# A change to a kernel

A Trainium2 kernel in raw Bass. Each change is traced through the code before it is run; then its result is given, and at the end why.

## The inputs

From the reference program:

~~~python
kernel_name = 'mk_decoder_preln_d1_seqx_r8_90e990'
~~~

The reference program's inputs, by name, type and shape:

~~~text
x: float32 [1, 1024, 128]
ctx_1024: float32 [1, 6404, 128]
L0_attn_down_w: float32 [128, 64]
L0_attn_down_b: float32 [64]
L0_attn_up_w: float32 [64, 128]
L0_attn_up_b: float32 [128]
L0_attn_norm1_w: float32 [64]
L0_attn_norm2_w: float32 [128]
L0_attn_qkv1_w: float32 [32, 96]
L0_attn_qkv1_b: float32 [96]
L0_attn_proj1_w: float32 [32, 32]
L0_attn_proj1_b: float32 [32]
L0_attn_rpb1: float32 [19, 8]
L0_attn_qkv2_w: float32 [32, 96]
L0_attn_qkv2_b: float32 [96]
L0_attn_proj2_w: float32 [32, 32]
L0_attn_proj2_b: float32 [32]
L0_attn_rpb2: float32 [39, 8]
L0_attn_ffn_w1: float32 [128, 256]
L0_attn_ffn_b1: float32 [256]
L0_attn_ffn_w2: float32 [256, 128]
L0_attn_ffn_b2: float32 [128]
L0_xattn_Wq: float32 [128, 128]
L0_ffn_router_w: float32 [128, 8]
L0_ffn_router_b: float32 [8]
L0_ffn_sw1: float32 [128, 256]
L0_ffn_sb1: float32 [256]
L0_ffn_sw2: float32 [256, 128]
L0_ffn_sb2: float32 [128]
L0_ffn_rw1: float32 [8, 128, 256]
L0_ffn_rb1: float32 [8, 256]
L0_ffn_rw2: float32 [8, 256, 128]
L0_ffn_rb2: float32 [8, 128]
~~~

## The kernel

This version passes the check below. Parts that the changes do not touch are left out, as marked.

~~~python
from contextlib import ExitStack
import concourse.bass as bass
from concourse import mybir
F32 = mybir.dt.float32
BF16 = mybir.dt.bfloat16
ALU = mybir.AluOpType
ACT = mybir.ActivationFunctionType
AX = mybir.AxisListType
P = 128
T = 1024
D = 128
NT = T // P
HALVES = 2
TH = NT // HALVES
CH = T // HALVES
DI = 64
C = DI // 2
HD = 4
HID = 256
NC = HID // P
# ... lines 21 to 24 left out
BRANCHES = (dict(w=10, groups=2, windows=(52, 51)), dict(w=20, groups=4, windows=(27, 25)))
# ... lines 26 to 34 left out
V_N2, V_B1, V_UPB, V_PB, V_N1, V_EB1 = 0, 1, 3, 4, 5, 7
NV = V_EB1 + EX * NC
R_DB, R_B2, R_RB = 0, DI, DI + D
NR = R_RB + E
def spread(ap, axis, n):
    ap = ap.unsqueeze(axis)
    shape = list(ap.shape)
    shape[axis] = n
    return ap.broadcast_to(shape)
def decoder_layer(nc, x, x_t, ctx_t, wq, wq_t, down_w, centre, identity, causal, up_w, proj_t, qkv_w,
                  bias10, bias20, fold, ffn_w1, ffn_w2, router_w, tri, cols, rows, moe_w1, moe_w2, moe_b2, out):
    with ExitStack() as stack:
        def sb(name, shape, dt=F32):
            return stack.enter_context(nc.sbuf_tensor(name, shape, dt))
        def sem(name):
            return stack.enter_context(nc.semaphore(name))
        ps = stack.enter_context(nc.psum_tensor("ps", [P, 8, 512], F32))
# ... lines 52 to 54 left out
        wq_sb = sb("wq_sb", [P, D])
# ... lines 56 to 58 left out
        ident = sb("ident", [P, P])
        causal_sb = sb("causal_sb", [P, P])
        up_sb = sb("up_sb", [C, 2, D])
        upb_sb = sb("upb_sb", [DI, D])
        projT_sb = sb("projT_sb", [C, 2, P])
# ... lines 64 to 69 left out
        cols_sb = sb("cols_sb", [P, NV])
# ... lines 71 to 74 left out
        elems = [b["w"] * b["nh"] * b["w"] for b in BRANCHES]
        relb = [[sb(f"relb{b['w']}_{h}", [P, n]) for h in range(2)] for b, n in zip(BRANCHES, elems)]
# ... lines 77 to 80 left out
        pu = [sb(f"pu{b['w']}", [P, 4, D]) for b in BRANCHES]
        out_bias = sb("out_bias", [P, 1])
        st = sb("st", [P, NT, 6])
        mv = sb("mv", [P, NT, 2])
        rstd0 = sb("rstd0", [P, NT])
        xn = sb("xn", [P, NT, D])
        xs = sb("xs", [P, NT, D])
        xi = sb("xi", [P, NT, DI])
        xi2 = sb("xi2", [P, NT, DI])
        ss = sb("ss", [P, NT])
# ... lines 91 to 100 stand in the diff
        xp = [sb(f"xp_{h}", [P, TH, D]) for h in range(2)]
        sq = [sb(f"sq_{h}", [P, TH, D]) for h in range(2)]
# ... lines 103 to 105 left out
        ffn_hid = [sb(f"ffn_hid_{h}", [P, NC, CH]) for h in range(2)]
# ... lines 107 to 113 left out
        kT = sb("kT", [P, T])
        gT = sb("gT", [P, T])
        v_sb = sb("v_sb", [P, NT, D])
        pr = sb("pr", [P, 2, T])
        prT = sb("prT", [P, 2, T])
# ... lines 119 to 125 stand in the diff
        lsum = [sb(f"lsum_{h}", [P, TH]) for h in range(2)]
        gt = [sb(f"gt_{h}", [P, TH, E * E]) for h in range(2)]
        eq = [sb(f"eq_{h}", [P, TH, E * E]) for h in range(2)]
# ... lines 129 to 134 stand in the diff
        ld_vec = sem("ld_vec")
        ld_proj = sem("ld_proj")
        ld_ctx = sem("ld_ctx")
        ld_qkvw = sem("ld_qkvw")
        ld_bias = sem("ld_bias")
# ... lines 140 to 146 left out
        win_clear = sem("win_clear")
        casts = sem("casts")
        relb_ready = sem("relb_ready")
        setup_ps = sem("setup_ps")
        downc_ready = sem("downc_ready")
        pu_ready = sem("pu_ready")
        out_bias_ready = sem("out_bias_ready")
# ... lines 154 to 160 left out
        xn_ready = sem("xn_ready")
        win_ps = [sem("win10_ps"), sem("win20_ps")]
# ... lines 163 to 168 stand in the diff
        ot_ps = [sem("ot10_ps"), sem("ot20_ps")]
        ot_ready = [sem("ot10_ready"), sem("ot20_ready")]
# ... lines 171 to 182 left out
        ffn_h_ready = sem("ffn_h_ready")
# ... lines 184 to 191 left out
        k_ready = sem("k_ready")
        g_ps = sem("g_ps")
        g_ready = sem("g_ready")
        v_ps = sem("v_ps")
        v_ready = sem("v_ready")
# ... lines 197 to 206 left out
        xf_ready = sem("xf_ready")
# ... lines 208 to 216 left out
        acc_start = sem("acc_start")
        moe_h_ps = sem("moe_h_ps")
        moe_h_ready = sem("moe_h_ready")
        moe_ps = sem("moe_ps")
        moe_taken = sem("moe_taken")
# ... lines 222 to 227 stand in the diff
            if t < 4:
                return [("act" if t % 2 else "dve", 0, t + 1)]
            return [("dve", 0, 4), ("act", 4, t + 1)]
        def pT_count(t, engine):
            return sum(e == engine for u in range(t + 1) for e, _, _ in pT_parts(u))
# ... lines 233 to 239 left out
        def _(sp):
            sp.dma_start(xT_sb[:], x_t).then_inc(ld_xT, 16)
            sp.dma_start(rows_sb[:], rows.partition_broadcast(P)).then_inc(ld_vec, 16)
            sp.dma_start(cols_sb[:], cols).then_inc(ld_vec, 16)
            sp.dma_start(ident[:], identity).then_inc(ld_vec, 16)
# ... lines 245 to 247 left out
            sp.dma_start(wq_sb[:], wq).then_inc(ld_ctx, 16)
            sp.dma_start(projT_sb[:], proj_t).then_inc(ld_proj, 16)
            sp.dma_start(up_sb[:], up_w.rearrange("(b c) n -> c b n", b=2)).then_inc(ld_proj, 16)
            sp.dma_start(upb_sb[:], up_w).then_inc(ld_proj, 16)
            sp.dma_start(relb[1][1][:], bias20).then_inc(ld_bias, 16)
            sp.dma_start(relb[0][1][:], bias10).then_inc(ld_bias, 16)
# ... lines 254 to 263 left out
            for h in range(HALVES):
                for t in range(TH):
                    sp.wait_ge(moe_taken, (h * EX + EX - 1) * TH + t + 1)
                    sp.dma_start(out_v[:, h * TH + t, :], acc[:, h * TH + t, :]).then_inc(stored, 16)
            sp.wait_ge(stored, 16 * NT)
        @block.gpsimd
        def _(pool):
            steps = [0]
            def step(ins):
                steps[0] += 1
                ins.then_inc(pool_step, 1)
            def settle():
                pool.wait_ge(pool_step, steps[0])
# ... lines 277 to 290 left out
            for b in (1, 0):
# ... lines 292 to 295 left out
                for g in range(br["groups"]):
                    p = g * br["slots"]
                    v = relb[b][0][p:p + 1, :].rearrange("p (i h j) -> p i h j", i=w, h=br["nh"])
                    pool.tensor_scalar_add(v[:, 0:s, :, s:w], v[:, 0:s, :, s:w], -100.0).then_inc(relb_ready, 1)
                    parts += 1
                    pool.wait_ge(relb_ready, parts)
                    pool.tensor_scalar_add(v[:, s:w, :, 0:s], v[:, s:w, :, 0:s], -100.0).then_inc(relb_ready, 1)
                    parts += 1
                    pool.wait_ge(relb_ready, parts)
# ... lines 305 to 310 left out
            pool.tensor_copy(ident16[:], ident[:]).then_inc(casts, 1)
            pool.tensor_copy(causal16[:], causal_sb[:]).then_inc(casts, 1)
            for h in range(HALVES):
# ... lines 314 to 318 left out
                pool.tensor_tensor(xs[:, hs, :], xs[:, hs, :],
                                   spread(rows_sb[:, R_B2:R_B2 + D], 1, TH), ALU.add).then_inc(xs_ready, 1)
# ... lines 321 to 324 left out
        def window_part(b, h):
            a, z = BRANCHES[b]["first"]
            cut = BRANCHES[b]["windows"][0] * BRANCHES[b]["w"] - a
            src = ps[0:C, 2 + 2 * b:4 + 2 * b, :].rearrange("p a n -> p (a n)")
            if h == 0:
                return winT[b][0:C, a:a + cut], src[:, 0:cut]
            return winT[b][0:C, XCOLS + z + cut:XCOLS + z + T], src[:, cut:T]
        @block.scalar
        def _(act):
            act.dma_start(down_sb[:], down_w).then_inc(ld_down, 16)
            act.dma_start(centre_sb[:], centre).then_inc(ld_down, 16)
            act.dma_start(x_sb[:], x.rearrange("o (t p) d -> (o p) t d", p=P)).then_inc(ld_x, 16)
# ... lines 337 to 345 stand in the diff
            window_cols(1, 1)
            window_cols(0, 0)
            window_cols(0, 1)
            def qkv_copy(b, h):
                br = BRANCHES[b]
                act.wait_ge(qkv_ps[b], h + 1)
                src = ps[:, qkv_bank(b, h), 0:br["w"] * br["cols"]].rearrange("p (i n) -> p i n", i=br["w"])
                act.activation(qkv[b][h][:], src, ACT.Copy).then_inc(qkv_act[b], 1)
            qkv_copy(1, 0)
            qkv_copy(0, 0)
            act.wait_ge(k_ps, 1)
            act.activation(kT[:].rearrange("p (a n) -> p a n", a=2), ps[:, 6:8, :], ACT.Copy).then_inc(k_ready, 1)
            act.wait_ge(setup_ps, 2)
            act.wait_ge(cleared, 2)
# ... lines 360 to 376 stand in the diff
                act.activation(sc[b][:], sc[b][:], ACT.Exp).then_inc(exp_ready[b], 1)
            def ot_copy(b, h):
                act.wait_ge(ot_ps[b], h + 1)
                if h:
                    act.wait_ge(xc_ps[b], h)
                act.activation(ot[b][:], ps[:, bank(h, 1 - b), 0:ot[b].shape[1]], ACT.Copy).then_inc(ot_ready[b], 1)
            def xc20_copy(h):
# ... lines 384 to 387 left out
                for a in range(2):
                    src = ps[:, bank(h, 2 + a), :].rearrange("p (i c s) -> p i c s", i=2, s=br["slots"])
                    src = src[:, :, 0:br["chunks"], 0:n]
                    dst = xcT[:, at:at + n * br["w"]].rearrange("p (s c i) -> p i c s", c=br["chunks"], i=4)
                    act.activation(dst[:, 2 * a:2 * a + 2], src, ACT.Identity,
                                   bias=out_bias[:, 0:1]).then_inc(xc20_ready, 1)
            def hT_copy(h):
                act.wait_ge(hT_ps, h + 1)
                act.activation(hT[h][:], ps[:, bank(h, 3), :], ACT.Copy,
                               scale=cols_sb[:, V_N2:V_N2 + 1]).then_inc(hT_ready, 1)
            def ffn_gelu(h):
                for c in range(NC):
                    act.wait_ge(ffn_h_ps, h * NC + c + 1)
                    act.activation(ffn_hid[h][:, c, :], ps[:, bank(h, c), :], ACT.Gelu,
                                   bias=cols_sb[:, V_B1 + c:V_B1 + c + 1]).then_inc(ffn_h_ready, 1)
            def xlT_copy(h):
                act.wait_ge(xlT_ps, h + 1)
                act.activation(xlT[h][:], ps[:, bank(h, 3), :], ACT.Copy).then_inc(xlT_ready, 1)
            def softmax(t):
                act.wait_ge(max_ready, t + 1)
                if t >= 2:
                    act.wait_ge(pT_ps, parts_before(t - 1))
                n = P * (t + 1)
                act.activation(pr[:, t % 2, 0:n], score_banks(t)[:, 0:n], ACT.Exp, bias=nmx[:, t:t + 1],
                               accum_out=den[:, t:t + 1]).then_inc(p_ready, 1)
            def pT_copy(t):
                for n, (engine, a, z) in enumerate(pT_parts(t)):
                    if engine == "act":
                        act.wait_ge(pT_ps, parts_before(t) + n + 1)
                        if t >= 2:
                            act.wait_ge(pv_ps, t - 1)
                        act.activation(prT[:, t % 2, a * P:z * P], ps[:, bank(t // TH, 2), 0:(z - a) * P],
                                       ACT.Copy).then_inc(pT_act, 1)
            def xfT_copy(h):
                act.wait_ge(xfT_ps, h + 1)
                act.activation(xfT[h][:], ps[:, bank(h, 2), :], ACT.Copy).then_inc(xfT_ready, 1)
# ... lines 424 to 426 left out
            def wT_copy(h):
                act.wait_ge(wT_ps, h + 1)
                act.activation(wT[h][:], ps[0:EX, bank(h, 2), :], ACT.Copy).then_inc(wT_ready, 1)
            def moe_gelu(h, e):
                k = h * EX + e
                for c in range(NC):
                    act.wait_ge(moe_h_ps, k * NC + c + 1)
                    if k >= 2:
                        act.wait_ge(moe_ps, k - 1)
# ... lines 436 to 452 stand in the diff
            pT_copy(1)
# ... lines 454 to 486 stand in the diff
            for e in range(EX):
                moe_gelu(1, e)
        @block.vector
        def _(dve):
            steps = [0]
            def step(ins):
                steps[0] += 1
                ins.then_inc(dve_step, 1)
            def settle():
                dve.wait_ge(dve_step, steps[0])
            for b in (1, 0):
# ... lines 498 to 501 left out
                dve.memset(winT[b][0:C, XCOLS + z + T:2 * XCOLS], 0.0).then_inc(win_clear, 1)
                dve.memset(winT[b][C:C + 1, :], 1.0).then_inc(win_clear, 1)
# ... lines 504 to 512 left out
            dve.tensor_tensor(xi[:], ps[:, 1, :].rearrange("p (t n) -> p t n", t=NT),
                              spread(rstd0[:], 2, DI), ALU.mult).then_inc(xi_taken, 1)
# ... lines 515 to 519 left out
            dve.tensor_reduce(ss[:], xi2[:], AX.X, ALU.add).then_inc(ss_ready, 1)
            dve.wait_ge(stats0, NT)
            for t in range(NT):
                step(dve.tensor_scalar(xn[:, t, :], x_sb[:, t, :], mv[:, t, 0:1], rstd0[:, t:t + 1],
                                       ALU.subtract, ALU.mult))
# ... lines 525 to 531 stand in the diff
            def heads(ap, nh, d):
                return ap.rearrange("p i (h d) -> p i h d", d=HD)[:, :, :, d]
# ... lines 534 to 581 stand in the diff
                    dve.wait_ge(ot_ps[b], h)
# ... lines 583 to 589 stand in the diff
                br = BRANCHES[0]
                dve.wait_ge(xc_ps[0], h + 1)
# ... lines 592 to 594 left out
                for a in range(2):
                    chunks = br["chunks"] - a
                    src = ps[:, bank(h, a), :].rearrange("p (i c s) -> p i c s", i=2, s=br["slots"])
                    dst = xcT[:, at:at + (n + 1) * br["w"]]
                    for i in range(2):
                        j = 2 * a + i
                        d = dst[:, j:j + n * br["w"]].rearrange("p (s k) -> p k s", k=br["w"])[:, 0:4 * chunks - 3:4, :]
                        dve.tensor_tensor(d, src[:, i, 0:chunks, 0:n], d, ALU.add).then_inc(xc_ready, 1)
            def xp_squares(h):
                hs = slice(h * TH, (h + 1) * TH)
                dve.wait_ge(xc_tok_ps, h + 1)
                dve.tensor_tensor(xp[h][:], ps[:, bank(h, 2), :].rearrange("p (t d) -> p t d", t=TH), xn[:, hs, :],
                                  ALU.add).then_inc(xp_ready, 1)
                dve.wait_ge(xp_ready, h + 1)
                step(dve.tensor_tensor(sq[h][:], xp[h][:], xp[h][:], ALU.mult))
                settle()
                dve.tensor_reduce(ss2[h][:], sq[h][:], AX.X, ALU.add).then_inc(ss2_ready, 1)
            def xp_norm(h):
                dve.wait_ge(rstd2_ready, h + 1)
                dve.tensor_tensor(sq[h][:], xp[h][:], spread(rstd2[h][:], 2, D), ALU.mult).then_inc(h_ready, 1)
# ... lines 615 to 620 left out
            def layernorm(src, h, stats, rstd_ready, ready):
                dve.wait_ge(stats, TH * (h + 1))
                dve.wait_ge(rstd_ready, h + 1)
                for t in range(TH):
                    dve.tensor_scalar(xl[h][:, t, :], src[:, t, :], mv2[h][:, t, 0:1], rstd3[h][:, t:t + 1],
                                      ALU.subtract, ALU.mult).then_inc(ready, 1)
            def x1_moments(h):
                dve.wait_ge(ffn_ps, h + 1)
                dve.wait_ge(xs_ready, h + 1)
                dve.tensor_tensor(x1[h][:], ps[:, bank(h, 2), :].rearrange("p (t d) -> p t d", t=TH),
                                  xs[:, h * TH:(h + 1) * TH, :], ALU.add).then_inc(x1_ready, 1)
                dve.wait_ge(x1_ready, h + 1)
                moments(x1[h], h, stats2)
            def x1_norm(h):
                layernorm(x1[h], h, stats2, rstd3_ready, xl_ready)
            def row_max(t):
                dve.wait_ge(s_ps, t + 1)
                dve.tensor_reduce(nmx[:, t:t + 1], score_banks(t)[:, 0:P * (t + 1)], AX.X, ALU.max,
                                  negate=True).then_inc(max_ready, 1)
            def pT_copy(t):
                for n, (engine, a, z) in enumerate(pT_parts(t)):
                    if engine == "dve":
                        dve.wait_ge(pT_ps, parts_before(t) + n + 1)
                        if t >= 2:
                            dve.wait_ge(pv_ps, t - 1)
                        dve.tensor_copy(prT[:, t % 2, a * P:z * P],
                                        ps[:, bank(t // TH, 2), 0:(z - a) * P]).then_inc(pT_dve, 1)
            def x2_tile(t):
                h = t // TH
                dve.wait_ge(p_ready, t + 1)
                step(dve.reciprocal(rden[:, t:t + 1], den[:, t:t + 1]))
                settle()
                dve.wait_ge(pv_ps, t + 1)
                dve.scalar_tensor_tensor(x2[h][:, t % TH, :], ps[:, bank(h, 3), 0:D], rden[:, t:t + 1],
                                         x1[h][:, t % TH, :], ALU.mult, ALU.add).then_inc(x2_ready, 1)
# ... lines 656 to 660 left out
            def router_logits(h):
# ... lines 662 to 667 left out
                dve.tensor_tensor(lg[h][:], lg[h][:], spread(lmx[h][:], 2, E), ALU.subtract).then_inc(lg_ready, 1)
            def router(h):
# ... lines 670 to 682 left out
                step(dve.tensor_tensor(gt[h][:], gt[h][:], eq[h][:], ALU.add))
                settle()
                step(dve.tensor_reduce(eq[h][:, :, 0:E], gt[h][:].rearrange("p t (e f) -> p t e f", e=E), AX.X, ALU.add))
                settle()
                dve.scalar_tensor_tensor(wts[h][:, :, 0:E], eq[h][:, :, 0:E], 2.0, lg[h][:], ALU.is_lt, ALU.mult)\
# ... lines 688 to 695 stand in the diff
                    dve.wait_ge(wts_ready, h + 1)
                    dve.wait_ge(acc_start, h + 1)
# ... lines 698 to 700 left out
                for t in range(TH):
                    g = h * TH + t
# ... lines 703 to 771 stand in the diff
            router(1)
            acc_begin(1)
            for e in range(EX):
                moe_add(1, e)
        @block.tensor
        def _(pe):
            def mm(dst, lhs, rhs, start=True, stop=True):
                return pe.matmul(dst, lhs, rhs, start=start, stop=stop)
            pe.wait_ge(ld_down, 32)
            mm(ps[:, 7, 0:DI], centre_sb[:], down_sb[:]).then_inc(setup_ps, 1)
# ... lines 782 to 795 left out
            def qkv_rows(b, h):
                br = BRANCHES[b]
                pe.wait_ge(win_ready[b], h + 1)
# ... lines 799 to 801 left out
                for i in range(br["w"]):
                    for g in range(br["groups"]):
                        last = mm(ps[g * s:(g + 1) * s, qkv_bank(b, h), i * n:(i + 1) * n], cols[:, i, :],
                                  qkvw_sb[:, b, g * n:(g + 1) * n])
                last.then_inc(qkv_ps[b], 1)
            pe.wait_ge(xin_ready, 1)
            pe.wait_ge(ld_vec, 48)
# ... lines 809 to 842 stand in the diff
                    last = mm(ps[:, bank(h, 1 - b), c * s:(c + 1) * s],
                              ox[b][:, 4 * c:4 * c + 4, :].rearrange("p i c -> p (i c)"), fold_ap)
                last.then_inc(ot_ps[b], 1)
            def out_project(b, h):
# ... lines 847 to 858 stand in the diff
                    last = mm(ps[:, at + i // 2, (i % 2) * 256:(i % 2) * 256 + cols], pu[b][:, i, :], ot[b][:, 0:cols])
                last.then_inc(xc_ps[b], 1)
            def to_tokens(h):
                pe.wait_ge(xc_ready, 4 * (h + 1))
                pe.wait_ge(xc20_ready, 2 * (h + 1))
                for t in range(TH):
                    at = MARGIN + (h * TH + t) * P
                    last = pe.transpose(ps[:, bank(h, 2), t * P:(t + 1) * P], xcT[:, at:at + P], ident[:])
                last.then_inc(xc_tok_ps, 1)
            def h_columns(h):
                pe.wait_ge(h_ready, h + 1)
                for t in range(TH):
                    last = pe.transpose(ps[:, bank(h, 3), t * P:(t + 1) * P], sq[h][:, t, :], ident[:])
                last.then_inc(hT_ps, 1)
            def ffn_hidden(h):
                pe.wait_ge(hT_ready, h + 1)
                for c in range(NC):
                    mm(ps[:, bank(h, c), :], ffn_w1_sb[:, c * P:(c + 1) * P], hT[h][:]).then_inc(ffn_h_ps, 1)
            def ffn_output(h):
                pe.wait_ge(xp_ready, h + 1)
                pe.wait_ge(ffn_h_ready, NC * (h + 1))
                for t in range(TH):
                    for c in range(NC):
                        last = mm(ps[:, bank(h, 2), t * D:(t + 1) * D], ffn_hid[h][:, c, t * P:(t + 1) * P],
                                  ffn_w2_sb[:, c, :], start=(c == 0), stop=(c == NC - 1))
                last.then_inc(ffn_ps, 1)
            def xl_columns(h):
                pe.wait_ge(xl_ready, TH * (h + 1))
                for t in range(TH):
                    last = pe.transpose(ps[:, bank(h, 3), t * P:(t + 1) * P], xl[h][:, t, :], ident[:])
                last.then_inc(xlT_ps, 1)
            def scores(t):
                h = t // TH
                if t % TH == 0:
# ... lines 893 to 899 stand in the diff
                    pe.wait_ge(p_ready, t - back + 1)
                q = xlT[h][:, (t % TH) * P:(t % TH + 1) * P]
                for a in range(t // 4 + 1):
                    n = min(512, P * (t + 1) - a * 512)
                    dst = score_banks(t)[:, a * 512:a * 512 + n]
# ... lines 905 to 915 left out
            def p_columns(t, n):
# ... lines 917 to 921 left out
                for k in range(a, z):
                    last = pe.transpose(ps[:, bank(t // TH, 2), (k - a) * P:(k - a + 1) * P],
                                        pr[:, t % 2, k * P:(k + 1) * P], ident[:])
# ... lines 925 to 932 stand in the diff
                    last = mm(ps[:, bank(t // TH, 3), 0:D], prT[:, t % 2, k * P:(k + 1) * P], v_sb[:, k, :],
                              start=(k == 0), stop=(k == t))
                last.then_inc(pv_ps, 1)
            def xf_columns(h):
                pe.wait_ge(xf_ready, TH * (h + 1))
# ... lines 938 to 957 left out
            def hidden(h, e):
                k = h * EX + e
                if k == 0:
                    pe.wait_ge(ld_moe, 48)
                    pe.wait_ge(p_ready, TH)
                for c in range(NC):
                    if k:
                        pe.wait_ge(moe_h_ready, NC * (k - 1) + c + 1)
                    mm(ps[:, c, :], moe_w1_sb[:, e, c * P:(c + 1) * P], xfT[h][:]).then_inc(moe_h_ps, 1)
            def output(h, e):
                k = h * EX + e
                pe.wait_ge(moe_h_ready, NC * (k + 1))
                if k == 0:
                    pe.wait_ge(wT_ready, 1)
                elif k == 1:
                    pe.wait_ge(acc_start, 1)
                else:
                    pe.wait_ge(moe_taken, TH * (k - 1))
                for t in range(TH):
                    for c in range(NC):
# ... lines 978 to 1045 stand in the diff
            weight_rows(1)
            expert_bias(1)
            for e in range(EX):
                if e + 1 < EX:
                    hidden(1, e + 1)
# ... lines 1051 to 1112 left out
~~~

## The check

Each version is built for the chip and then run in the instruction-level simulator with its race detector on. The run must end, and the outputs must be finite and agree with the reference within bounds. A version can fail by a data race, a semaphore race, a deadlock, NaN or inf, wrong values, a read of memory that it has not written, or a refusal by the build. The simulator fills memory that was never written with NaN and refuses most reads of bytes that still belong to an earlier tile. The race detector takes semaphore waits and drains, with what follows from them, as order. Queue order serves between TensorE's matmuls and transposes, except in the row-tile case below; on another engine it does not order a compute instruction's write after an earlier compute instruction's read, whatever the distance. It also counts as data races, when nothing orders them, two engines on one PSUM bank and 32-partition quadrant, reads included; two matmuls from different row tiles of one tiling mode into one bank and quadrant; and two Pool instructions in which different Q7 cores both read or both write the same 16 partitions, the cores being counted from each operand's start partition. A wait on an engine's compute instruction covers its earlier compute instructions. Most reads of SBUF or PSUM bytes last written under another tensor's name are refused, padding included.

## Change 1, to the kernel above

~~~diff
--- before.py
+++ after.py
@@ -91,10 +91,11 @@
         rstd1 = sb("rstd1", [P, NT])
         winT = [sb(f"winT{b['w']}", [C + 1, HALVES * XCOLS]) for b in BRANCHES]
         qkv = [[sb(f"qkv{b['w']}_{h}", [P, b["w"], b["cols"]]) for h in range(2)] for b in BRANCHES]
-        prod = sb("prod", [P, HD, elems[1]])
+        prod = [sb(f"prod{b['w']}", [P, HD, n]) for b, n in zip(BRANCHES, elems)]
+        half_ident = sb("half_ident", [P, P])
         sc = [sb(f"sc{b['w']}", [P, n]) for b, n in zip(BRANCHES, elems)]
         stat = [sb(f"stat{b['w']}", [P, 3, b["w"] * b["nh"]]) for b in BRANCHES]
-        ou = [sb(f"ou{b['w']}", [P, HD, b["w"] * b["nh"]]) for b in BRANCHES]
+        ou = sb("ou", [P, HD, BRANCHES[0]["w"] * BRANCHES[0]["nh"]])
         ox = [sb(f"ox{b['w']}", [P, 4 * b["chunks"], C]) for b in BRANCHES]
         ot = [sb(f"ot{b['w']}", [P, b["chunks"] * b["slots"]]) for b in BRANCHES]
         xcT = sb("xcT", [P, 1100])
@@ -119,7 +120,6 @@
         nmx = sb("nmx", [P, NT])
         den = sb("den", [P, NT])
         rden = sb("rden", [P, NT])
-        x2 = [sb(f"x2_{h}", [P, TH, D]) for h in range(2)]
         xfT = [sb(f"xfT_{h}", [P, CH]) for h in range(2)]
         lg = [sb(f"lg_{h}", [P, TH, E]) for h in range(2)]
         lmx = [sb(f"lmx_{h}", [P, TH]) for h in range(2)]
@@ -129,6 +129,7 @@
         wts = [sb(f"wts_{h}", [P, TH, EX]) for h in range(2)]
         wT = [sb(f"wT_{h}", [EX, CH]) for h in range(2)]
         acc = sb("acc", [P, NT, D])
+        x2 = [acc[:, h * TH:(h + 1) * TH, :] for h in range(2)]
         ld_down = sem("ld_down")
         ld_xT = sem("ld_xT")
         ld_x = sem("ld_x")
@@ -163,6 +164,11 @@
         win_ready = [sem("win10_ready"), sem("win20_ready")]
         qkv_ps = [sem("qkv10_ps"), sem("qkv20_ps")]
         qkv_act = [sem("qkv10_act"), sem("qkv20_act")]
+        half_ready = sem("half_ready")
+        qk_ready = [sem("qk10_ready"), sem("qk20_ready")]
+        qk_ps = [sem("qk10_ps"), sem("qk20_ps")]
+        wv_ready = [sem("wv10_ready"), sem("wv20_ready")]
+        wv_ps = [sem("wv10_ps"), sem("wv20_ps")]
         sc_ready = [sem("sc10_ready"), sem("sc20_ready")]
         exp_ready = [sem("exp10_ready"), sem("exp20_ready")]
         ox_ready = [sem("ox10_ready"), sem("ox20_ready")]
@@ -222,6 +228,18 @@
         block = stack.enter_context(nc.Block())
         def qkv_bank(b, h):
             return 4 * h + 1 - b
+        def window_sum(b, h):
+            if b == 0:
+                return ps[:, 4 * h + 1:4 * h + 2, 0:400]
+            return ps[:, 4 * h + 2:4 * h + 4, 0:400]
+        def window_out(b, h):
+            return ps[:, 4 * h + 1 - b, 0:HD * BRANCHES[b]["w"] * BRANCHES[b]["nh"]]
+        def qk_parts(h):
+            return 2 if h == 0 else HD
+        def values_on_pe(b, h):
+            return b == 1 or h == 1
+        def wv_before(b, h):
+            return sum(values_on_pe(b, u) for u in range(h + 1))
         def bank(h, n):
             return 4 * h + n
         def pT_parts(t):
@@ -337,9 +355,10 @@
             act.wait_ge(setup_ps, 1)
             act.activation(downc[:], ps[:, 7, 0:DI], ACT.Copy).then_inc(downc_ready, 1)
             act.wait_ge(ld_vec, 48)
+            act.activation(half_ident[:], ident[:], ACT.Copy, scale=0.5).then_inc(half_ready, 1)
             def window_cols(b, h):
                 act.wait_ge(win_ps[b], 1)
-                act.wait_ge(win_clear, 5)
+                act.wait_ge(win_clear, 4)
                 dst, src = window_part(b, h)
                 act.activation(dst, src, ACT.Copy, scale=cols_sb[0:C, V_N1 + b:V_N1 + b + 1]).then_inc(win_ready[b], 1)
             act.wait_ge(win_ready[1], 1)
@@ -360,17 +379,16 @@
             for b in range(2):
                 for g in range(4):
                     r = slice(32 * g, 32 * g + 32)
-                    act.activation(pu[b][r, g, :], ps[r, 2, 128 * b:128 + 128 * b], ACT.Copy).then_inc(pu_ready, 1)
-            act.activation(out_bias[:], ps[:, 2, 256:257], ACT.Identity,
+                    act.activation(pu[b][r, g, :], ps[r, 0, 128 * b:128 + 128 * b], ACT.Copy).then_inc(pu_ready, 1)
+            act.activation(out_bias[:], ps[:, 0, 256:257], ACT.Identity,
                            bias=cols_sb[:, V_UPB:V_UPB + 1]).then_inc(out_bias_ready, 1)
-            qkv_copy(1, 1)
-            qkv_copy(0, 1)
-            act.wait_ge(g_ps, 1)
-            act.activation(gT[:].rearrange("p (a n) -> p a n", a=2), ps[:, 6:8, :], ACT.Copy,
-                           scale=float(D) ** -0.5).then_inc(g_ready, 1)
+            def g_copy():
+                act.wait_ge(g_ps, 1)
+                act.activation(gT[:].rearrange("p (a n) -> p a n", a=2), ps[:, 0:2, :], ACT.Copy,
+                               scale=float(D) ** -0.5).then_inc(g_ready, 1)
             def v_copy():
                 act.wait_ge(v_ps, 1)
-                act.activation(v_sb[:].rearrange("p (a t) d -> p a (t d)", a=2), ps[:, 6:8, :],
+                act.activation(v_sb[:].rearrange("p (a t) d -> p a (t d)", a=2), ps[:, 0:2, :],
                                ACT.Copy).then_inc(v_ready, 1)
             def window_exp(b, h):
                 act.wait_ge(sc_ready[b], h + 1)
@@ -436,17 +454,21 @@
                     i = V_EB1 + e * NC + c
                     act.activation(hid[:, k % 2, c, :], ps[:, c, :], ACT.Gelu,
                                    bias=cols_sb[:, i:i + 1]).then_inc(moe_h_ready, 1)
+            qkv_copy(0, 1)
             window_exp(1, 0)
-            v_copy()
             window_exp(0, 0)
+            qkv_copy(1, 1)
             ot_copy(1, 0)
             xc20_copy(0)
             ot_copy(0, 0)
+            window_exp(0, 1)
             hT_copy(0)
             ffn_gelu(0)
+            g_copy()
+            v_copy()
             xlT_copy(0)
+            window_exp(1, 1)
             softmax(0)
-            window_exp(1, 1)
             softmax(1)
             pT_copy(0)
             softmax(2)
@@ -454,33 +476,32 @@
             softmax(3)
             pT_copy(2)
             pT_copy(3)
-            window_exp(0, 1)
+            ot_copy(1, 1)
+            xc20_copy(1)
+            ot_copy(0, 1)
             xfT_copy(0)
             router_exp(0)
             wT_copy(0)
             moe_gelu(0, 0)
-            ot_copy(1, 1)
             moe_gelu(0, 1)
-            xc20_copy(1)
-            ot_copy(0, 1)
+            hT_copy(1)
             moe_gelu(0, 2)
+            ffn_gelu(1)
             moe_gelu(0, 3)
-            hT_copy(1)
             moe_gelu(0, 4)
-            ffn_gelu(1)
+            xlT_copy(1)
             moe_gelu(0, 5)
+            softmax(4)
+            softmax(5)
+            pT_copy(4)
             moe_gelu(0, 6)
-            xlT_copy(1)
-            softmax(4)
-            moe_gelu(0, 7)
-            pT_copy(4)
-            softmax(5)
-            moe_gelu(0, 8)
             pT_copy(5)
             softmax(6)
             pT_copy(6)
+            moe_gelu(0, 7)
             softmax(7)
             pT_copy(7)
+            moe_gelu(0, 8)
             xfT_copy(1)
             router_exp(1)
             wT_copy(1)
@@ -525,7 +546,6 @@
             dve.wait_ge(rstd1_ready, 1)
             dve.tensor_tensor(xi2[:], xi[:], spread(rstd1[:], 2, DI), ALU.mult).then_inc(xin_ready, 1)
             dve.wait_ge(win_clear, 4)
-            dve.memset(winT[0][0:C, 0:1], 0.0).then_inc(win_clear, 1)
             dve.wait_ge(win_ps[1], 1)
             dst, src = window_part(1, 0)
             dve.tensor_scalar(dst, src, cols_sb[0:C, V_N1 + 1:V_N1 + 2], None, ALU.mult).then_inc(win_ready[1], 1)
@@ -534,48 +554,57 @@
             SHAPE = "p (i h j) -> p i h j"
             def window_products(b, h):
                 br = BRANCHES[b]
-                w, nh, n = br["w"], br["nh"], elems[b]
+                w, nh = br["w"], br["nh"]
                 dve.wait_ge(qkv_act[b], h + 1)
+                if h and values_on_pe(b, h - 1):
+                    dve.wait_ge(wv_ps[b], wv_before(b, h - 1))
                 t = qkv[b][h]
                 for d in range(HD):
                     q = heads(t[:, :, 0:HD * nh], nh, d)
                     k = heads(t[:, :, HD * nh:2 * HD * nh], nh, d).rearrange("p j h -> p h j")
-                    step(dve.tensor_tensor(prod[:, d, 0:n].rearrange(SHAPE, i=w, h=nh),
-                                           spread(q, 3, w), spread(k, 1, w), ALU.mult))
+                    product = dve.tensor_tensor(prod[b][:, d, :].rearrange(SHAPE, i=w, h=nh),
+                                                spread(q, 3, w), spread(k, 1, w), ALU.mult)
+                    if qk_parts(h) == HD:
+                        product.then_inc(qk_ready[b], 1)
+                        continue
+                    step(product)
+                    if d % 2:
+                        settle()
+                        dve.tensor_tensor(prod[b][:, d - 1, :], prod[b][:, d - 1, :], prod[b][:, d, :],
+                                          ALU.add).then_inc(qk_ready[b], 1)
             def window_scores(b, h):
-                w, n = BRANCHES[b]["w"], elems[b]
-                settle()
-                step(dve.tensor_tensor(prod[:, 0:2, 0:n], prod[:, 0:2, 0:n], prod[:, 2:4, 0:n], ALU.add))
-                settle()
-                step(dve.tensor_tensor(prod[:, 0, 0:n], prod[:, 0, 0:n], prod[:, 1, 0:n], ALU.add))
-                settle()
-                if h == 0:
-                    dve.wait_ge(relb_ready, 8 if b else 12)
-                step(dve.scalar_tensor_tensor(sc[b][:], prod[:, 0, 0:n], float(HD) ** -0.5, relb[b][h][:],
-                                              ALU.mult, ALU.add))
-                settle()
-                rows3 = sc[b][:].rearrange("p (r j) -> p r j", j=w)
-                step(dve.tensor_reduce(stat[b][:, 0, :], rows3, AX.X, ALU.max))
-                settle()
-                dve.tensor_tensor(rows3, rows3, spread(stat[b][:, 0, :], 2, w), ALU.subtract).then_inc(sc_ready[b], 1)
+                w = BRANCHES[b]["w"]
+                dve.wait_ge(qk_ps[b], h + 1)
+                scores = window_sum(b, h).rearrange("p a (r j) -> p a r j", j=w)
+                rows4 = sc[b][:].rearrange("p (a r j) -> p a r j", a=b + 1, j=w)
+                top = stat[b][:, 0, :].rearrange("p (a r) -> p a r", a=b + 1)
+                step(dve.tensor_reduce(top, scores, AX.X, ALU.max))
+                settle()
+                dve.tensor_tensor(rows4, scores, spread(top, 3, w), ALU.subtract).then_inc(sc_ready[b], 1)
             def window_weighted(b, h):
                 br = BRANCHES[b]
-                w, nh, n = br["w"], br["nh"], elems[b]
+                w, nh = br["w"], br["nh"]
                 dve.wait_ge(exp_ready[b], h + 1)
                 rows3 = sc[b][:].rearrange("p (r j) -> p r j", j=w)
-                step(dve.tensor_reduce(stat[b][:, 1, :], rows3, AX.X, ALU.add))
-                settle()
-                step(dve.reciprocal(stat[b][:, 2, :], stat[b][:, 1, :]))
                 t = qkv[b][h]
                 for d in range(HD):
                     v = heads(t[:, :, 2 * HD * nh:3 * HD * nh], nh, d).rearrange("p j h -> p h j")
-                    step(dve.tensor_tensor(prod[:, d, 0:n].rearrange(SHAPE, i=w, h=nh),
-                                           sc[b][:].rearrange(SHAPE, i=w, h=nh), spread(v, 1, w), ALU.mult))
+                    dve.tensor_tensor(prod[b][:, d, :].rearrange(SHAPE, i=w, h=nh),
+                                      sc[b][:].rearrange(SHAPE, i=w, h=nh), spread(v, 1, w),
+                                      ALU.mult).then_inc(wv_ready[b], 1)
+                step(dve.tensor_reduce(stat[b][:, 1, :], rows3, AX.X, ALU.add))
+                settle()
+                step(dve.reciprocal(stat[b][:, 2, :], stat[b][:, 1, :]))
             def window_values(b, h):
                 br = BRANCHES[b]
-                w, nh, n = br["w"], br["nh"], elems[b]
-                settle()
-                step(dve.tensor_reduce(ou[b][:], prod[:, :, 0:n].rearrange("p d (r j) -> p d r j", j=w), AX.X, ALU.add))
+                w, nh = br["w"], br["nh"]
+                if values_on_pe(b, h):
+                    dve.wait_ge(wv_ps[b], wv_before(b, h))
+                    values = window_out(b, h).rearrange("p (d r) -> p d r", d=HD)
+                else:
+                    dve.wait_ge(wv_ready[b], HD * (h + 1))
+                    step(dve.tensor_reduce(ou[:], prod[b][:].rearrange("p d (r j) -> p d r j", j=w), AX.X, ALU.add))
+                    values = ou[:]
                 settle()
                 dve.wait_ge(cleared, 4)
                 if h:
@@ -583,7 +612,7 @@
                 for g in range(br["groups"]):
                     r = slice(g * br["slots"], (g + 1) * br["slots"])
                     dst = ox[b][r, 0:w, g * HD * nh:(g + 1) * HD * nh].rearrange("p i (h d) -> p d i h", d=HD)
-                    src = ou[b][r, :, :].rearrange("p d (i h) -> p d i h", h=nh)
+                    src = values[r].rearrange("p d (i h) -> p d i h", h=nh)
                     rec = spread(stat[b][r, 2, :].rearrange("p (i h) -> p i h", h=nh), 1, HD)
                     dve.tensor_tensor(dst, src, rec, ALU.mult).then_inc(ox_ready[b], 1)
             def xc_add(h):
@@ -688,8 +717,8 @@
                    .then_inc(wts_ready, 1)
             def acc_begin(h):
                 dve.wait_ge(b2_ps, h + 1)
-                dve.tensor_tensor(acc[:, h * TH:(h + 1) * TH, :], ps[:, bank(h, 3), :].rearrange("p (t d) -> p t d", t=TH),
-                                  x2[h][:], ALU.add).then_inc(acc_start, 1)
+                dve.wait_ge(xf_ready, TH * (h + 1))
+                dve.tensor_tensor(x2[h], ps[:, bank(h, 3), :].rearrange("p (t d) -> p t d", t=TH), x2[h], ALU.add).then_inc(acc_start, 1)
             def moe_add(h, e):
                 k = h * EX + e
                 if e == 0:
@@ -703,69 +732,69 @@
                     dve.scalar_tensor_tensor(acc[:, g, :], ps[:, 2 + k % 2, t * D:(t + 1) * D], wts[h][:, t, e:e + 1],
                                              acc[:, g, :], ALU.mult, ALU.add).then_inc(moe_taken, 1)
             window_products(1, 0)
+            window_products(0, 0)
             window_scores(1, 0)
-            window_products(0, 0)
+            window_weighted(1, 0)
             window_scores(0, 0)
-            window_weighted(1, 0)
-            window_values(1, 0)
             window_weighted(0, 0)
             window_values(0, 0)
+            window_values(1, 0)
+            window_products(0, 1)
             window_products(1, 1)
             xc_add(0)
             xp_squares(0)
+            window_scores(0, 1)
             xp_norm(0)
+            window_weighted(0, 1)
+            x1_moments(0)
             window_scores(1, 1)
-            x1_moments(0)
             x1_norm(0)
-            window_products(0, 1)
+            window_weighted(1, 1)
             row_max(0)
             row_max(1)
             pT_copy(0)
             x2_tile(0)
             row_max(2)
-            window_scores(0, 1)
+            window_values(0, 1)
             pT_copy(1)
             x2_tile(1)
             row_max(3)
             pT_copy(2)
             x2_tile(2)
+            window_values(1, 1)
             pT_copy(3)
             x2_tile(3)
             x2_moments(0)
             x2_norm(0)
-            window_weighted(1, 1)
+            xc_add(1)
             router_logits(0)
             router(0)
-            window_values(1, 1)
-            window_weighted(0, 1)
+            xp_squares(1)
             acc_begin(0)
-            window_values(0, 1)
             moe_add(0, 0)
+            xp_norm(1)
             moe_add(0, 1)
-            xc_add(1)
-            xp_squares(1)
-            xp_norm(1)
+            x1_moments(1)
             moe_add(0, 2)
+            x1_norm(1)
             moe_add(0, 3)
+            row_max(4)
             moe_add(0, 4)
-            x1_moments(1)
-            x1_norm(1)
-            moe_add(0, 5)
-            row_max(4)
-            moe_add(0, 6)
             pT_copy(4)
             x2_tile(4)
             row_max(5)
-            moe_add(0, 7)
+            moe_add(0, 5)
             pT_copy(5)
             x2_tile(5)
             row_max(6)
-            moe_add(0, 8)
             pT_copy(6)
+            moe_add(0, 6)
             x2_tile(6)
             row_max(7)
             pT_copy(7)
+            moe_add(0, 7)
             x2_tile(7)
+            moe_add(0, 8)
             x2_moments(1)
             x2_norm(1)
             router_logits(1)
@@ -809,34 +838,67 @@
             channels(1)
             channels(0)
             pe.wait_ge(ld_qkvw, 16)
-            pe.wait_ge(win_clear, 5)
+            pe.wait_ge(win_clear, 4)
             qkv_rows(1, 0)
             pe.wait_ge(xi_taken, 1)
             qkv_rows(0, 0)
             pe.wait_ge(ld_proj, 48)
-            pe.wait_ge(win_ready[0], 2)
+            pe.wait_ge(qkv_act[1], 1)
             for b in range(2):
-                mm(ps[:, 2, 128 * b:128 + 128 * b], projT_sb[:, b, :], up_sb[:, b, :])
-            mm(ps[:, 2, 256:257], upb_sb[:], cols_sb[0:DI, V_PB:V_PB + 1]).then_inc(setup_ps, 1)
+                mm(ps[:, 0, 128 * b:128 + 128 * b], projT_sb[:, b, :], up_sb[:, b, :])
+            mm(ps[:, 0, 256:257], upb_sb[:], cols_sb[0:DI, V_PB:V_PB + 1]).then_inc(setup_ps, 1)
             pe.wait_ge(win_ready[1], 2)
-            qkv_rows(1, 1)
-            qkv_rows(0, 1)
-            pe.wait_ge(k_ready, 1)
-            for a in range(2):
-                last = mm(ps[:, 6 + a, :], wq_sb[:], kT[:, a * 512:(a + 1) * 512])
-            last.then_inc(g_ps, 1)
-            pe.wait_ge(g_ready, 1)
-            for t in range(NT):
-                last = pe.transpose(ps[:, 6 + t // 4, (t % 4) * P:(t % 4 + 1) * P], kT[:, t * P:(t + 1) * P], ident[:])
-            last.then_inc(v_ps, 1)
+            def qk_sum(b, h, n):
+                banks = window_sum(b, h)
+                if n == 0:
+                    pe.wait_ge(qkv_act[b], h + 1)
+                    if b == 1 and h == 0:
+                        pe.wait_ge(win_ready[0], 2)
+                        pe.wait_ge(half_ready, 1)
+                    if b == 1 and h == 1:
+                        pe.wait_ge(k_ready, 1)
+                pe.wait_ge(qk_ready[b], sum(qk_parts(u) for u in range(h)) + n + 1)
+                src = prod[b][:, n * HD // qk_parts(h), :]
+                for a in range(b + 1):
+                    last = mm(banks[:, a, :], half_ident[:], src[:, 400 * a:400 * a + 400],
+                              start=(n == 0), stop=(n == qk_parts(h) - 1))
+                if n == qk_parts(h) - 1:
+                    last.then_inc(qk_ps[b], 1)
+                if n == 0:
+                    if h == 0:
+                        pe.wait_ge(relb_ready, 8 if b else 12)
+                    else:
+                        pe.wait_ge(ld_bias, 32)
+                    for a in range(b + 1):
+                        mm(banks[:, a, :], ident[:], relb[b][h][:, 400 * a:400 * a + 400], start=False, stop=False)
+            def value_sum(b, h, d):
+                w = BRANCHES[b]["w"]
+                n = w * BRANCHES[b]["nh"]
+                if b == 1 and h == 0:
+                    pe.wait_ge(pu_ready, 8)
+                    pe.wait_ge(out_bias_ready, 1)
+                pe.wait_ge(wv_ready[b], HD * h + d + 2)
+                src = prod[b][:, d:d + 2, :].rearrange("p d (r j) -> p d r j", j=w)
+                dst = window_out(b, h)[:, d * n:(d + 2) * n].rearrange("p (d r) -> p d r", d=2)
+                for j in range(w):
+                    last = mm(dst, ident[:], src[:, :, :, j], start=(j == 0), stop=(j == w - 1))
+                if d + 2 == HD:
+                    last.then_inc(wv_ps[b], 1)
+            def scores_side():
+                pe.wait_ge(ffn_h_ready, NC)
+                for a in range(2):
+                    last = mm(ps[:, a, :], wq_sb[:], kT[:, a * 512:(a + 1) * 512])
+                last.then_inc(g_ps, 1)
+            def v_rows():
+                pe.wait_ge(g_ready, 1)
+                for t in range(NT):
+                    last = pe.transpose(ps[:, t // 4, (t % 4) * P:(t % 4 + 1) * P], kT[:, t * P:(t + 1) * P], ident[:])
+                last.then_inc(v_ps, 1)
             def out_columns(b, h):
                 br = BRANCHES[b]
                 pe.wait_ge(ox_ready[b], br["groups"] * (h + 1))
                 if h == 0:
                     pe.wait_ge(ld_ffn, 48)
-                    pe.wait_ge(qkv_act[b], 1)
-                else:
-                    pe.wait_ge(qkv_act[b], 2)
                 s = br["slots"]
                 fold_ap = fold_sb[:, 0:64] if b == 0 else fold_sb[:, 64:96]
                 for c in range(br["chunks"]):
@@ -847,12 +909,6 @@
                 br = BRANCHES[b]
                 s, n = br["slots"], br["chunks"]
                 pe.wait_ge(ot_ready[b], h + 1)
-                if b == 1:
-                    if h == 0:
-                        pe.wait_ge(pu_ready, 8)
-                        pe.wait_ge(out_bias_ready, 1)
-                    else:
-                        pe.wait_ge(v_ready, 1)
                 at = bank(h, 2 * b)
                 for i in range(4):
                     cols = (n if i < 2 or br["w"] % 4 == 0 else n - 1) * s
@@ -893,7 +949,7 @@
                     pe.wait_ge(xlT_ready, h + 1)
                     pe.wait_ge(ffn_h_ready, NC * (h + 1))
                 if t == 0:
-                    pe.wait_ge(g_ready, 1)
+                    pe.wait_ge(v_ready, 1)
                     pe.wait_ge(casts, 2)
                 back = 2 if h == 0 else 1
                 if t % TH >= back:
@@ -925,8 +981,6 @@
                 last.then_inc(pT_ps, 1)
             def values(t):
                 columns_copied(t, len(pT_parts(t)))
-                if t == 0:
-                    pe.wait_ge(v_ready, 1)
                 if t % TH:
                     pe.wait_ge(x2_ready, t)
                 for k in range(t + 1):
@@ -978,68 +1032,94 @@
                         last = mm(ps[:, 2 + k % 2, t * D:(t + 1) * D], hid[:, k % 2, c, t * P:(t + 1) * P],
                                   moe_w2_sb[:, e, c, :], start=(c == 0), stop=(c == NC - 1))
                 last.then_inc(moe_ps, 1)
+            qk_sum(1, 0, 0)
+            qk_sum(1, 0, 1)
+            qkv_rows(0, 1)
+            qk_sum(0, 0, 0)
+            qk_sum(0, 0, 1)
+            value_sum(1, 0, 0)
+            value_sum(1, 0, 2)
+            qkv_rows(1, 1)
             out_columns(1, 0)
             out_project(1, 0)
             out_columns(0, 0)
             out_project(0, 0)
+            for n in range(HD):
+                qk_sum(0, 1, n)
             to_tokens(0)
+            qk_sum(1, 1, 0)
+            qk_sum(1, 1, 1)
             h_columns(0)
             ffn_hidden(0)
+            qk_sum(1, 1, 2)
             ffn_output(0)
+            qk_sum(1, 1, 3)
+            scores_side()
+            v_rows()
             xl_columns(0)
             scores(0)
-            for t in range(TH):
-                if t + 1 < TH:
-                    scores(t + 1)
-                p_columns(t, 0)
-                values(t)
+            scores(1)
+            value_sum(0, 1, 0)
+            p_columns(0, 0)
+            values(0)
+            scores(2)
+            value_sum(0, 1, 2)
+            p_columns(1, 0)
+            values(1)
+            scores(3)
+            value_sum(1, 1, 0)
+            p_columns(2, 0)
+            values(2)
+            value_sum(1, 1, 2)
+            p_columns(3, 0)
+            values(3)
+            out_columns(1, 1)
+            out_project(1, 1)
+            out_columns(0, 1)
+            out_project(0, 1)
             xf_columns(0)
             router_logits(0)
             hidden(0, 0)
+            to_tokens(1)
             weight_rows(0)
             expert_bias(0)
             hidden(0, 1)
             output(0, 0)
-            out_columns(1, 1)
+            h_columns(1)
             hidden(0, 2)
-            out_project(1, 1)
             output(0, 1)
-            out_columns(0, 1)
+            ffn_hidden(1)
             hidden(0, 3)
-            out_project(0, 1)
+            ffn_output(1)
             output(0, 2)
-            to_tokens(1)
             hidden(0, 4)
             output(0, 3)
-            h_columns(1)
+            xl_columns(1)
             hidden(0, 5)
-            ffn_hidden(1)
+            scores(4)
             output(0, 4)
-            ffn_output(1)
-            hidden(0, 6)
-            output(0, 5)
-            xl_columns(1)
-            hidden(0, 7)
-            scores(4)
-            output(0, 6)
             p_columns(4, 0)
             scores(5)
             p_columns(4, 1)
-            hidden(0, 8)
+            hidden(0, 6)
             values(4)
             p_columns(5, 0)
-            output(0, 7)
+            output(0, 5)
             p_columns(5, 1)
             scores(6)
             values(5)
-            output(0, 8)
+            hidden(0, 7)
             p_columns(6, 0)
+            output(0, 6)
             p_columns(6, 1)
             scores(7)
             values(6)
+            hidden(0, 8)
             p_columns(7, 0)
+            output(0, 7)
             p_columns(7, 1)
             values(7)
+            output(0, 8)
             xf_columns(1)
             router_logits(1)
             hidden(1, 0)
~~~

### Trace

1. The hunks, in the diff's order.
- Buffers: `prod` splits per branch, `half_ident` is added, `ou` shrinks to branch 0, `x2` becomes a view of `acc`.
- Semaphores: half_ready, and the qk and wv ready/ps pairs.
- Helpers: `window_sum` (banks 4h+1, or 4h+2 and 4h+3), `window_out` (bank 4h+1-b), `qk_parts`, `values_on_pe`.
- ACT: `half_ident` is written, win_clear drops 5 to 4, pu and out_bias read bank 0, g and v read banks 0 and 1, and the schedule is reordered.
- DVE: the winT[0] column-0 memset goes; window products, scores, weighted and values are rewritten; `acc_begin` works in place; the schedule is reordered.
- PE: pu matmuls go to bank 0; `qk_sum`, `value_sum`, `scores_side` and `v_rows` are added; waits move; the schedule is reordered.

2. Memset removal. `dve.memset(winT[0][0:C, 0:1], 0.0)` was the fifth win_clear increment. The loop over `(1, 0)` prints two increments per branch, so 4 is reachable. Whether column 0 is also cleared in lines 498 to 501 cannot be seen. No fault can rest on that.

3. Setup in bank 0. PE waits `qkv_act[1], 1`, so ACT has read bank 0 before the projection matmuls overwrite it. ACT reads after `setup_ps, 2`. `value_sum(1, 0, 0)`, the next writer of bank 0, waits `pu_ready, 8` and `out_bias_ready, 1`. Closed.

4. Score sums, h=0. `window_products(1, 0)` adds pairs into slots 0 and 2, giving qk_ready[1]=2. `qk_sum` reads slots n*4//2 = 0 and 2 and waits for 1, then 2. The 0.5 of `half_ident` equals HD**-0.5. Banks 2 and 3 are free after `win_ready[0], 2`. Each bank gets one starting matmul and then the bias with start=False. The Trainium skill's PSUM page has the first matmul clear the bank's written-bits and later ones accumulate, which fits. `window_scores` has one PSUM tensor input per instruction, with three free dims.

5. Are the prod rewrites ordered? `window_weighted` overwrites prod[b] after `window_scores` waited for `qk_ps[b]`, which PE raises on its last matmul of the sum. `window_products(1, 1)` waits `wv_ps[1]` at 1. Branch 0 of half 0 is reduced on DVE, and a `settle()` follows before prod[0] is rewritten. All ordered.

6. Value sums. `value_sum(0, 1, 0)` writes bank 5 once wv_ready[0] reaches 6; DVE had finished reading the scores there. `value_sum(1, 1, 0)` writes bank 4 after `qkv_act[1]` reached 2 in `qk_sum(1, 1, 0)`. `window_values(0, 1)` waits for wv_before(0,1)=1 and `window_values(1, 1)` for 2, which match the increments. `out_columns` reuses these banks only after ox_ready. Banks 6 and 7 for `qk_sum(1, 1, 0)` are protected by `k_ready, 1`.

7. `x2` inside `acc`. `acc_begin` waits `xf_ready` at TH*(h+1) and adds in place. Tiles 4 to 7 lie in the other half of `acc`, apart from `moe_add(0, e)`. No conflict appears.

8. Queues in half 0. ACT runs `qkv_copy(0, 1)`, `window_exp(1, 0)`, `window_exp(0, 0)`, `qkv_copy(1, 1)`. The last needs `qkv_rows(1, 1)`, which follows `value_sum(1, 0, 2)` and so needs `window_weighted(1, 0)`; that needs only the first exp. `window_exp(1, 1)` follows `xlT_copy(0)`, whose source `x1_norm(0)` precedes `window_weighted(1, 1)` on DVE. In the score loop DVE issues row_max(0) and row_max(1) before `x2_tile(0)`, so ACT may run softmax(0) and softmax(1) before any copy. Tiles 1 and 3 are copied by ACT and tiles 0 and 2 by DVE. This part progresses.

9. Queues in half 1 up to tile 4. `hidden(0, 5)` needs `moe_gelu(0, 4)`, which needs `output(0, 2)`. `scores(4)` needs `xlT_copy(1)`, which follows that gelu. `row_max(4)` follows `moe_add(0, 3)`, fed by `output(0, 3)`. ACT then runs `moe_gelu(0, 5)` and `softmax(4)`, p_ready reaches 5, and PE passes `output(0, 4)`, `p_columns(4, 0)` and `scores(5)`.

10. Can ACT's next instruction start? ACT's new order is `softmax(4)`, `softmax(5)`, `pT_copy(4)`. `softmax(5)` opens with `act.wait_ge(max_ready, t + 1)`, that is 6. The sixth increment comes from `row_max(5)`. DVE's order is `moe_add(0, 4)`, `pT_copy(4)`, `x2_tile(4)`, `row_max(5)`. So `row_max(5)` sits behind `x2_tile(4)`, which executes `dve.wait_ge(pv_ps, t + 1)`, that is 5.

11. What raises pv_ps to 5? PE's `values(4)`, which begins with `columns_copied(t, len(pT_parts(t)))`. For t=4, `pT_parts` returns `[("dve", 0, 4), ("act", 4, 5)]`, two parts. The second is copied by ACT's `pT_copy(4)`, writing prT columns 512 to 640 and raising pT_act. `values(4)` reads prT at k=4, exactly that slice. The body of `columns_copied` is left out, but it is called with both parts, so it has to cover the ACT part.

12. The ring: ACT `softmax(5)` waits for DVE `row_max(5)`; DVE `x2_tile(4)` in front of it waits for PE `values(4)`; PE waits for ACT `pT_copy(4)`; that copy is queued behind `softmax(5)`. Could another instruction supply the count? pT_act before this point comes only from tiles 1 and 3. max_ready comes only from `row_max`, pv_ps only from `values`. The version before had ACT run `pT_copy(4)` ahead of `softmax(5)`, so its ring was open.

13. Does the rest of the diff break the ring? `hidden(0, 6)` before `values(4)` needs only `moe_gelu(0, 5)`, which is done. DVE has no row_max(5) earlier. For tile 6, ACT runs `pT_copy(5)` before `softmax(6)`, so only tile 4 is inverted. Engine queues hold program order, so no schedule escapes.

14. Weighing: buffers, banks and counts of the new window path hold up as far as printed. The inverted pair `softmax(5)`, `pT_copy(4)` against `x2_tile(4)`, `row_max(5)` stops ACT, DVE and PE on every schedule. The one unseen clearing in step 2 would matter only if column 0 had no other writer. The forecast is a deadlock.

Verdict before the run: it deadlocks (chance of passing: 4 in 100).

### Result

The version deadlocked.

~~~text
DeadlockException: Deadlock detected!
simulate(): machine quiescent with 9 timeline(s) still parked — deadlock:
  Core 0: DVE waits for PE, PE waits for ACT, ACT waits for DVE.
  Core 0: DVE is stuck at I-748 (TensorScalarPtr, kernel.py:683): pv_ps (Sem190) is 4 and must be >= 5. PE I-1599 (Matmult, kernel.py:808) would add 1, but comes 5 instructions after I-1594, where PE is stuck; 3 more instructions would add to it.
  Core 0: PE is stuck at I-1594 (EventSemaphore, just before kernel.py:808): pT_act (Sem188) is 2 and must be >= 3. ACT I-317 (Activation, kernel.py:437) would add 1, but comes 3 instructions after I-313, where ACT is stuck; 3 more instructions would add to it.
  Core 0: ACT is stuck at I-313 (EventSemaphore, just before kernel.py:429): max_ready (Sem185) is 5 and must be >= 6. DVE I-750 (TensorReduce, kernel.py:667) would add 1, but comes 1 instruction after I-748, where DVE is stuck; 2 more instructions would add to it.
  Core 0: SP is stuck at I-75 (DMACopy, kernel.py:285): moe_taken (Sem208) is 20 and must be >= 33. DVE I-753 (TensorScalarPtr, kernel.py:732) would add 1, but comes 3 instructions after I-748, where DVE is stuck; 51 more instructions would add to it.
  Core 0: PL is stuck at I-169 (TensorScalarPtr, kernel.py:300): stats3 (Sem192) is 4 and must be >= 8. DVE I-809 (BNStatsAggregate, kernel.py:649) would add 1, but comes 43 in
~~~

## Trying a fix

Steps 10 to 12 found it: DVE lacks pv_ps 5 (at 4), PE pT_act 3 (at 2), ACT max_ready 6 (at 5). SP's moe_taken 20 and PL's stats3 4 only follow. ACT must issue `pT_copy(4)` before `softmax(5)`; tiles 5 to 7 are already ordered.

~~~diff
--- before.py
+++ after.py
@@ -493,6 +493,6 @@
             moe_gelu(0, 5)
             softmax(4)
+            pT_copy(4)
             softmax(5)
-            pT_copy(4)
             moe_gelu(0, 6)
             pT_copy(5)
~~~

With `pT_copy(4)` first, pT_act reaches 3, `values(4)` raises pv_ps to 5, and `row_max(5)` can release `softmax(5)`. The printed order then progresses through tile 7 and `moe_gelu(0, 8)`. No count or buffer changes. The remaining risk is a fault the deadlock hid, above all an unwritten column 0 of `winT[0]`, whose memset went, or a left-out wait in the second half. No such fault is indicated by the message, so a pass is likely. Chance of passing: 88 in 100.

The patched version passed the check.

The run confirms the order of ACT's queue as the fault; the patched version was not run on a chip. The swap cures it and adds no wait. It takes back one line of the new order, and gives up no overlap that DVE's order allowed: `row_max(5)` stands behind `x2_tile(4)` there. By the printed waits, moving `row_max(5)` ahead of `x2_tile(4)` would also open the ring, but no run tested that alone.

## Why change 1 failed

The rule comes from the code: each engine meets its waits in queue order, so a count cannot arrive if its producer stands behind a wait that needs it. Before the change, ACT's queue had the copy of tile 4 ahead of the softmax of tile 5.

A chip would hang as well. The debugging page of the Trainium skill names an unsatisfiable set of semaphore waits as a cause of hangs. Not run on a chip.

The trace in hindsight. The forecast was right, on the real cause. Steps 10 to 12 decided it, and they hold.

Step 2 left the column-0 clearing open, and step 11 rested partly on the left-out body of `columns_copied`; the message's `pT_act` requirement of 3 settles the latter. The lines that clear column 0 stay unseen, but the patched version keeps the memset's removal and passes, so the removal did no harm to the check.

To carry over. When a change reorders the queue of any engine, follow each chain of waits from engine to engine, with the semaphore counts, and check that on no engine the producer of a count stands behind a wait that needs it.
